# A change to a kernel

A Trainium2 kernel in raw Bass. Each change is traced through the code before it is run; then its result is given, and at the end why.

## The inputs

From the reference program:

~~~python
kernel_name = 'mk_vit_tower_postln_d1_tok_img256_r4_00bbb9'
~~~

The reference program's inputs, by name, type and shape:

~~~text
x: float32 [64, 64, 64, 1]
L0_tok_p_w: float32 [32, 3]
L0_tok_p_b: float32 [32]
L0_tok_fw: float32 [4, 2, 32, 32, 12, 12, 2]
L0_tok_w1_w: float32 [4, 32, 32]
L0_tok_w1_b: float32 [4, 32]
L0_tok_w2_w: float32 [4, 32, 32]
L0_tok_w2_b: float32 [4, 32]
L0_tok_q1_w: float32 [4, 32]
L0_tok_q1_b: float32 [4]
L0_tok_q2_w: float32 [1, 4]
L0_tok_q2_b: float32 [1]
L0_attn_Wq_comp: float32 [64, 64]
L0_attn_Wkv_comp: float32 [64, 64]
L0_attn_Wqc: float32 [64, 48]
L0_attn_Wqr: float32 [64, 16]
L0_attn_Wkc: float32 [64, 48]
L0_attn_Wkr: float32 [64, 16]
L0_attn_Wv: float32 [64, 64]
L0_ffn_router_w1: float32 [64, 32]
L0_ffn_router_b1: float32 [32]
L0_ffn_router_w2: float32 [32, 6]
L0_ffn_router_b2: float32 [6]
L0_ffn_expert_w1: float32 [6, 64, 64]
L0_ffn_expert_b1: float32 [6, 64]
L0_ffn_expert_w2: float32 [6, 64, 64]
L0_ffn_expert_b2: float32 [6, 64]
L0_ffn_expert_w3: float32 [6, 64, 64]
L0_ffn_expert_b3: float32 [6, 64]
~~~

## The kernel

This version passes the check below. Parts that the changes do not touch are left out, as marked.

~~~python
from contextlib import ExitStack
import numpy as np
import concourse.bass as bass
from concourse import mybir
F32 = mybir.dt.float32
F32R = mybir.dt.float32r
ALU = mybir.AluOpType
ACT = mybir.ActivationFunctionType
AX = mybir.AxisListType
B, S, C, L, NQ = 64, 64, 32, 4, 4
NKX, NKY = 24, 12
BP = B // 2
OG = C // 4
K6 = NKY // 2
PM = K6 * 2 * NKX
D, E, HID, RH = 64, 6, 64, 32
HR = 16
NEG = -3.0e38
LAYOUT = [("ident", 128), ("row_inv", 128), ("col_inv", 128), ("col_fwd", 64), ("row_fwd", 224),
          ("gx_part", 4), ("gy_row", 32), ("same", 16), ("rep", 128), ("pick_out", 128),
          ("gmodes", PM), ("quarter", 4), ("of_pair", BP),
          ("cos_q", 64), ("sin_q", 64), ("cos_k", 64), ("sin_k", 64), ("causal", 64), ("rank", 6), ("own", 16)]
AT = {}
for _name, _width in LAYOUT:
    AT[_name] = (sum(w for n, w in LAYOUT[:len(AT)]), _width)
NCONST = sum(w for _, w in LAYOUT)
def constants():
# ... lines 28 to 73 left out
    fields = np.stack([np.tile(grid[:, None], (1, S)), np.tile(grid[None], (S, 1)), np.ones((S, S))])
# ... lines 75 to 95 left out
    for n, m in (("cos", cos), ("sin", sin)):
        f[n + "_k"][:] = np.tile(m, (2, 1))
        f[n + "_q"][:] = np.tile(m, (2, 1)) / np.sqrt(D)
    f["causal"][:] = np.where(np.arange(64)[None] > (p % 64)[:, None], NEG, 0)
    f["rank"][:] = np.arange(E, 0, -1)
    f["own"][:] = p[:, None] // E == np.arange(16)
    return np.concatenate([f[n] for n, _ in LAYOUT], 1).astype(np.float32)
SMALL = [("px", 32), ("q1T", 4), ("w2n", L * 32), ("comps", 8), ("q1b", 1), ("q2", 1), ("q2b", 1),
         ("b1", L), ("w2b", L), ("WqcT", 64), ("WkvcT", 64), ("Wq", 64), ("Wqs", 64),
         ("Wk", 64), ("Wks", 64), ("Wv", 64), ("rw1", 32), ("rw2", 6), ("rb1", 1), ("rb2", 6),
         ("eb1", 3), ("eb2", 3), ("eb3", D)]
SAT = {}
for _name, _width in SMALL:
    SAT[_name] = (sum(w for n, w in SMALL[:len(SAT)]), _width)
NSMALL = sum(w for _, w in SMALL)
def program(nc, x, fw, w12, pT, small, ew, const, out):
    with ExitStack() as ctx:
        def sb(name, *shape, dtype=F32):
            return ctx.enter_context(nc.sbuf_tensor(name, [128, *shape], dtype))
        def sem(name):
            return ctx.enter_context(nc.semaphore(name))
        ps = ctx.enter_context(nc.psum_tensor("ps", [128, 8, 512], F32))
        cs = sb("cs", NCONST)
        sm = sb("sm", NSMALL)
        def K(name):
            a, w = AT[name]
            return cs[:, a:a + w]
        def W(name):
            a, w = SAT[name]
            return sm[:, a:a + w]
        H = sb("H", BP, K6, 2, NKX)
        Z = sb("Z", K6, NKX, BP, 2)
        G = sb("G", BP, 2, 4, 32)
        fws = sb("fws", K6 * NKX, 2, C)
        w1c = sb("w1c", 128)
        w2c = sb("w2c", 128)
        pbd = sb("pbd", 128)
        dc = sb("dc", K6, 2, NKX)
        qs_all = sb("qs_all", L, 2, 8, NQ)
        qs = sb("qs", 2, 8, NQ)
        Z1 = sb("Z1", K6, 2, 2, NKX)
        Zt = sb("Zt", OG, 2, 32, 2)
        V = sb("V", 2, OG, 128, dtype=F32R)
        ci = sb("ci", 2, 128, dtype=F32R)
        R = sb("R", 2, 32, 2, OG, 2)
        RT = sb("RT", 2, 2, 4, 2, 64)
        US = sb("US", OG, 128)
        U = sb("U", 2 * NKY, C)
        XS = sb("XS", NKY, 2, C)
        XT = sb("XT", PM)
        q1w2 = U[0:32, 0, 0:L * NQ]
        comp = sb("comp", 12)
        gxp = sb("gxp", 4)
        S0 = sb("S0", 4, 32)
        XN = R[:].rearrange("p a b c d e -> p (a b c d e)")
        XNT = RT[:].rearrange("p a b c d e -> p (a b c d e)")
        HC = Z1[:].rearrange("p a b c d -> p (a b c d)")[:, 0:PM]
        pb = Z1[:].rearrange("p a b c d -> p (a b c d)")[:, PM:PM + 128]
        PSEL = Z[:].rearrange("p a b c d -> p (a b c d)")[:, 0:BP * 128]
        load_s = sem("load_s")
        load_fw = sem("load_fw")
        load_w12 = sem("load_w12")
        load_p = sem("load_p")
        load_x = sem("load_x")
        load_xg = sem("load_xg")
        wr_zero = sem("wr_zero")
        w_neg = sem("w_neg")
        w1_neg = sem("w1_neg")
# ... lines 164 to 168 left out
        hc_ps = sem("hc_ps"); psel_ready = sem("psel_ready"); h0_ps = sem("h0_ps"); h0_sb = sem("h0_sb")
        g_init = sem("g_init")
        mix_pe = sem("mix_pe")
        z_act = sem("z_act"); z_dve = sem("z_dve")
        dc_ready = sem("dc_ready")
        h_whole = sem("h_whole")
        pe_w1 = sem("pe_w1"); pe_t = sem("pe_t"); pe_a = sem("pe_a"); pe_b = sem("pe_b")
        pe_c = sem("pe_c"); pe_tu = sem("pe_tu"); pe_d = sem("pe_d")
        pe_t2 = sem("pe_t2"); pe_w2 = sem("pe_w2"); pe_g = sem("pe_g")
        z1_re = sem("z1_re"); z1_im = sem("z1_im"); zt_0 = sem("zt_0"); zt_1 = sem("zt_1")
        v_first = sem("v_first"); v_rest = sem("v_rest")
        ci_first = sem("ci_first"); ci_rest = sem("ci_rest")
        r_ready = sem("r_ready"); us_ready = sem("us_ready"); rt_ready = sem("rt_ready"); u_ready = sem("u_ready")
        x_re = sem("x_re"); x_im = sem("x_im"); xt_ready = sem("xt_ready"); h_add = sem("h_add"); g_add = sem("g_add")
        stored = sem("stored")
        waited = sem("waited")
        tail_load = sem("tail_load")
        def r_part(h, q):
            return R[:].rearrange("p i g h o x -> p h o (i g) x")[:, h, 4 * q:4 * q + 4]
        def zt_copy(copy, half):
            src = ps[0:96, 4 + half, 0:384].rearrange("p (a g o) -> p g a o", g=2 * OG, o=2)
            return copy(Zt[0:96].rearrange("p g h a o -> p (g h) a o")[:, :, 12 * half:12 * half + 12, :], src)
        HB = (slice(0, 48), slice(64, 112))
        def xs_copy(copy, ri):
            return copy(XS[0:48, :, ri, :], ps[64 * ri:64 * ri + 48, 6, 0:384].rearrange("p (a c) -> p a c", c=C))
        block = ctx.enter_context(nc.Block())
        xg = x.rearrange("b (h t l z) (u y) o -> u z h l t b (y o)", h=2, t=8, l=2, u=2)
        Zf = Z[:].rearrange("p a b c d -> p (a b c d)")
        Hf = H[:].rearrange("p a b c d -> p (a b c d)")
        Ff = fws[:].rearrange("p a b c -> p (a b c)")
        NT = 16 * 128
        TOK, XTT, QT, KT = [Zf[:, NT * i:NT * i + NT] for i in range(4)]
        VT, PR, PT, Y1 = [Hf[:, NT * i:NT * i + NT] for i in range(4)]
        N1, N1T, T0, T1 = [Ff[:, NT * i:NT * i + NT] for i in range(4)]
        RHS = QT
        H1 = [KT[:, 512 * i:512 * i + 512] for i in range(3)]
        H2 = [VT[:, 512 * i:512 * i + 512] for i in range(3)]
        GP = PR[:, 0:1536]
        OUT = T0
# ... lines 208 to 224 left out
        T = {n: sem("t_" + n) for n in names}
        @block.sync
        def _(sp):
            sp.dma_start(XN.rearrange("p (b y) -> p b y", y=S), x.rearrange("(b i) x y o -> (i x) b (y o)", i=2)).then_inc(load_x, 16)
            sp.dma_start(cs[:], const).then_inc(load_s, 16)
            sp.dma_start(sm[:], small).then_inc(load_s, 16)
            sp.wait_ge(wr_zero, 1)
            for b in range(4):
                sp.dma_start(pbd[3 * b:3 * b + 3, 32 * b:32 * b + 32], pT).then_inc(load_p, 16)
            def layer_w12(l):
                for kyp in range(2):
                    for ri in range(2):
                        r = 64 * kyp + 32 * ri
                        sp.dma_start(w1c[r:r + 32, r:r + 32], w12[bass.ds(l, 1), 0, :, :].rearrange("a i o -> (a i) o")).then_inc(load_w12, 16)
                        sp.dma_start(w2c[r:r + 32, r:r + 32], w12[bass.ds(l, 1), 1, :, :].rearrange("a i o -> (a i) o")).then_inc(load_w12, 16)
            sp.dma_start(fws[:].rearrange("p a b c -> p (a b c)"), fw[0]).then_inc(load_fw, 16)
            layer_w12(0)
            with sp.Fori(0, L - 1) as l:
                sp.wait_ge(mix_pe, (l + 1) * 18)
                sp.dma_start(fws[:].rearrange("p a b c -> p (a b c)"), fw[bass.ds(l + 1, 1)].rearrange("a p n -> (a p) n")).then_inc(load_fw, 16)
                sp.wait_ge(pe_w2, (l + 1) * BP)
                layer_w12(l + 1)
            sp.wait_ge(mix_pe, L * 18)
            XG = fws[:].rearrange("p a b c -> p (a b c)")[:, 0:BP * 256].rearrange("p (b h l y) -> p h l b y", h=2, l=2, y=32)
            for q in range(NQ):
                for u in range(2):
                    for z in range(2):
                        for xh in range(2):
                            for xl in range(2):
                                r = 8 * u + 4 * z + q
                                sp.dma_start(XG[r:r + 113:16, xh, xl], xg[u, z, xh, xl]).then_inc(load_xg, 16)
            sp.wait_ge(T["zero"], 1)
            for e in range(E):
                r, q = slice(64 * (e % 2), 64 * (e % 2) + 64), 128 * (e // 2) + 64 * (e % 2)
                sp.dma_start(ew2[r, q:q + 64], ew[r, 384 + 64 * (e // 2):448 + 64 * (e // 2)]).then_inc(T["t_load"], 16)
                sp.dma_start(ew3[r, q:q + 64], ew[r, 576 + 64 * (e // 2):640 + 64 * (e // 2)]).then_inc(T["t_load"], 16)
            sp.wait_ge(pe_g, L * BP)
            sp.dma_start(ew1, ew[:, 0:384]).then_inc(T["t_load"], 16)
            od = out.rearrange("(h p i) x d -> p i x h d", p=2, i=2)
            ov = OUT.rearrange("p (h i d) -> p i h d", i=2, d=D)
            for n in range(8):
                i, j = n // 4, n % 4
                sp.wait_ge(T["y_sb"], n + 1)
                for p in range(2):
                    sp.dma_start(od[p, i][:, 4 * j:4 * j + 4], ov[64 * p:64 * p + 64, i, 4 * j:4 * j + 4]).then_inc(stored, 16)
            sp.wait_ge(stored, 16 * 16)
        @block.tensor
        def _(pe):
            mm = pe.matmul
            def own_wait():
                pe.sem_inc(waited, 1)
            pe.wait_ge(load_s, 32)
            for l in range(L):
                a = mm(ps[0:32, 0, 4 * l:4 * l + 4], W("w2n")[0:32, 32 * l:32 * l + 32], W("q1T")[0:32, :], start=True, stop=True)
            a.then_inc(setup_pe, 1)
            pe.wait_ge(setup_dve, 1)
            mm(ps[:, 1, 0:16], K("rep")[0:32, :], q1w2, start=True, stop=True)
            mm(ps[:, 2, 0:8], XT[0:32, 0:128], W("comps")[0:32, :], start=True, stop=True).then_inc(setup_pe, 1)
            for w, name in enumerate(("Wq", "Wqs", "Wk", "Wks", "Wv")):
                for i in range(2):
                    a = mm(ps[64 * i:64 * i + 64, 3, 64 * w:64 * w + 64], W("WqcT" if w < 2 else "WkvcT")[0:64, :], W(name)[0:64, :], start=True, stop=True)
            a.then_inc(T["w_ps"], 1)
            pe.wait_ge(load_x, 16)
            pe.wait_ge(setup_dve, 2)
            for j in range(4):
                for k in range(4):
                    c = 512 * j + 128 * k
                    a = pe.transpose(ps[:, j, 128 * k:128 * k + 128], XN[:, c:c + 128], K("ident"))
                a.then_inc(e_pe, 1)
            for j in range(4):
                pe.wait_ge((e_act, e_dve)[j % 2], j // 2 + 1)
                a = mm(ps[64 * (j % 2):64 * (j % 2) + 64, 4 + j // 2, :], K("col_fwd"), XNT[:, 512 * j:512 * j + 512], start=True, stop=True)
                if j % 2:
                    a.then_inc(e_pe, 1)
            for j in range(2):
                pe.wait_ge((e_act, e_dve)[j], 3)
                for k in range(4):
                    a = pe.transpose(ps[:, 6 + j, 128 * k:128 * k + 128], US[:, 4 * j + k, :], K("ident"))
                a.then_inc(e_pe, 1)
            pe.wait_ge(load_p, 64)
            mm(ps[:, 4, 0:PM], pbd[0:12, :], K("gmodes")[0:12, :], start=True, stop=True).then_inc(hc_ps, 1)
            pe.wait_ge(e_dve, 4)
            for j in range(2):
                a = mm(ps[0:112, 6, 0:384], K("row_fwd")[:, 112 * j:112 * j + 112],
                       U[:, NKY * j:NKY * j + NKY, :].rearrange("p a b -> p (a b)"), start=(j == 0), stop=(j == 1))
            a.then_inc(e_pe, 1)
            pe.wait_ge(e_dve, 5)
            pe.wait_ge(e_act, 4)
            xs = XS[0:48].rearrange("p (k a) b c -> p k (a b c)", a=2)
            for k in range(K6):
                a = pe.transpose(ps[:, 7, 48 * k:48 * k + 48], xs[:, k], K("ident")[0:48, 0:48])
            a.then_inc(e_pe, 1)
            pe.wait_ge(e_act, 5)
            pe.wait_ge(psel_ready, 1)
            for t in range(BP):
                if t >= 4:
                    pe.wait_ge(h0_sb, t - 3)
                mm(ps[:, t % 4, 0:PM], PSEL[:, 128 * t:128 * t + 128], XT[:, :], start=True, stop=True).then_inc(h0_ps, 1)
            def front(n, t):
                src = Z[:, :, :, bass.ds(t, 1), :]
                mm(ps[:, 4, 0:PM], w1c[:, :], src.rearrange("p k x a b -> p k (a b) x"), start=True, stop=True).then_inc(pe_w1, 1)
            def front_t(n):
                pe.wait_ge(z1_im, 4 * n + 4)
                for k in range(K6):
                    a = pe.transpose(ps[0:96, 4 + k // 3, 128 * (k % 3):128 * (k % 3) + 128],
                                     Z1[:, k].rearrange("p a b c -> p (a b c)"), K("ident"))
                a.then_inc(pe_t, 1)
            def front_a(n):
                pe.wait_ge(zt_0, n + 1)
                pe.wait_ge(zt_1, n + 1)
                for og in range(OG):
                    a = mm(ps[0:112, 4 + og // 4, 128 * (og % 4):128 * (og % 4) + 128],
                           Zt[0:96, og].rearrange("p h a b -> p (h a b)")[:, 0:112], K("row_inv")[0:96, :], start=True, stop=True)
                    if og % 4 == 3:
                        a.then_inc(pe_a, 1)
            def back1(n, q):
                for h in range(2):
                    pe.wait_ge(v_rest, 4 * n + 2 * q + h + 1)
                    if q == 1 and h == 1:
                        pe.wait_ge(g_add, n + 1)
                    for part in range(2):
                        a = mm(ps[:, 2 * q + h, :], ci[0:112, part, :],
                               V[0:112, h, 4 * q:4 * q + 4, :].rearrange("p a b -> p (a b)"), start=(part == 0), stop=(part == 1))
                    a.then_inc(pe_b, 1)
            def back2(n):
                pe.wait_ge(h_add, n + 1)
                for q in range(2):
                    pe.wait_ge(r_ready, 4 * n + 2 * q + 2)
                    own_wait()
                    for h in range(2):
                        a = mm(ps[64 * h:64 * h + 64, 6 + q, :], K("col_fwd"),
                               r_part(h, q), start=True, stop=True)
                    a.then_inc(pe_c, 1)
            def back3(n):
                for q in range(2):
                    pe.wait_ge(us_ready, 2 * n + q + 1)
                    for og in range(4):
                        a = pe.transpose(ps[:, 6 + q, 128 * og:128 * og + 128], US[:, 4 * q + og, :], K("ident"))
                    a.then_inc(pe_tu, 1)
            def back4(n):
                pe.wait_ge(u_ready, n + 1)
                for j in range(2):
                    a = mm(ps[0:112, 6, 0:384], K("row_fwd")[:, 112 * j:112 * j + 112],
                           U[:, NKY * j:NKY * j + NKY, :].rearrange("p a b -> p (a b)"), start=(j == 0), stop=(j == 1))
                a.then_inc(pe_d, 1)
            def grow(n):
                pe.wait_ge(rt_ready, 2 * n + 2)
                for v in range(2):
                    for xt in range(4):
                        a = mm(ps[32 * xt:32 * xt + 32, 3, 0:256], qs[:, v].rearrange("p a b -> p (a b)"),
                               RT[:, :, :, xt, v, :], start=(v == 0), stop=(v == 1))
                a.then_inc(pe_g, 1)
            def back5(n):
                pe.wait_ge(x_re, n + 1)
                pe.wait_ge(x_im, n + 1)
                own_wait()
                xs = XS[0:48].rearrange("p (k a) b c -> p k (a b c)", a=2)
                for k in range(K6):
                    a = pe.transpose(ps[:, 7, 48 * k:48 * k + 48], xs[:, k], K("ident")[0:48, 0:48])
                a.then_inc(pe_t2, 1)
            def back6(n):
                pe.wait_ge(xt_ready, n + 1)
                mm(ps[:, 6, 0:PM], w2c[:, :], XT[:, :], start=True, stop=True).then_inc(pe_w2, 1)
            with pe.Fori(0, L) as l:
                pe.wait_ge(h_whole, l + 1)
                pe.wait_ge(load_fw, l * 16 + 16)
                pe.wait_ge(w_neg, l * 2 + 2)
                for m in range(18):
# ... lines 393 to 395 left out
                    for s in range(8):
                        k, kxi = divmod(8 * m + s, NKX)
                        for kyp in range(2):
                            r = slice(64 * kyp, 64 * kyp + 64)
                            a = mm(ps[r, m % 4, 64 * s:64 * s + 64], fws[r, 8 * m + s].rearrange("p a b -> p (a b)"),
                                   H[r, :, k, :, kxi], start=True, stop=True)
                    a.then_inc(mix_pe, 1)
                pe.wait_ge(z_act, l * 9 + 9)
                pe.wait_ge(z_dve, l * 9 + 9)
                pe.wait_ge(q_cur, l + 1)
                pe.wait_ge(ci_rest, 1)
                pe.wait_ge(load_w12, l * 128 + 128)
                pe.wait_ge(w1_neg, l * 2 + 2)
# ... lines 409 to 436 left out
            for j in range(4):
# ... lines 438 to 449 left out
                a.then_inc(T["h_ps"], 1)
            def turn(j, bank0, src, ready, done):
                pe.wait_ge(ready, j + 1)
                for k in range(4):
                    c = 512 * j + 128 * k
                    a = pe.transpose(ps[:, bank0 + j, 128 * k:128 * k + 128], src[:, c:c + 128], K("ident"))
                a.then_inc(done, 1)
# ... lines 457 to 459 left out
            for j in range(4):
                if j >= 2:
                    pe.wait_ge(T["qk_mul"], 4 * j - 4)
                for w in range(4):
                    mm(ps[:, 4 * (j % 2) + w, :], wb[:, w, :], XTT[:, 512 * j:512 * j + 512], start=True, stop=True).then_inc(T["qk_ps"], 1)
            for j in range(4):
                pe.wait_ge(T["qk_mul"], 9 + j)
# ... lines 467 to 480 left out
            def values(j):
                pe.wait_ge(T["pt_sb"], j + 1)
                for k in range(4):
                    for i in range(2):
                        c = 512 * j + 128 * k + 64 * i
                        for p in range(2):
                            r = slice(64 * p, 64 * p + 64)
                            a = mm(ps[r, 4 + j, 128 * k + 64 * i:128 * k + 64 * i + 64], PT[r, c:c + 64], VT[r, c:c + 64], start=True, stop=True)
                a.then_inc(T["o_ps"], 1)
# ... lines 490 to 495 left out
            for j in range(4):
                if j < 3:
                    turn(j + 1, 0, N1, T["n1_sb"], T["nt_ps"])
                pe.wait_ge(T["nt_sb"], j + 1)
                mm(ps[0:64, 4 + j, :], wr1[:, :], N1T[:, 512 * j:512 * j + 512], start=True, stop=True).then_inc(T["rh_ps"], 1)
            pe.wait_ge(T["rh_sb"], 4)
            for g in range(16):
                a = mm(ps[:, 7, 12 * g:12 * g + 12], RHS[0:64, 128 * g:128 * g + 128], wr2[0:64].rearrange("p a b -> p (a b)"), start=True, stop=True)
            a.then_inc(T["lg_ps"], 1)
            pe.wait_ge(T["t_load"], 16 * 13)
            for n in range(8):
                i, j = n // 4, n % 4
                r = slice(64 * i, 64 * i + 64)
                for p in range(3):
                    m = 3 * n + p
                    if m >= 2:
                        pe.wait_ge(T["l1_sb"], m - 1)
                    mm(ps[:, m % 2, :], ew1[r, 128 * p:128 * p + 128], N1T[r, 512 * j:512 * j + 512], start=True, stop=True).then_inc(T["l1_ps"], 1)
                for p in range(3):
                    m = 3 * n + p
                    pe.wait_ge(T["l1_sb"], m + 1)
                    if m >= 2:
                        pe.wait_ge(T["l2_sb"], m - 1)
                    mm(ps[:, 2 + m % 2, :], ew2[:, 128 * p:128 * p + 128], H1[p], start=True, stop=True).then_inc(T["l2_ps"], 1)
                if n == 1:
                    pe.wait_ge(T["gate"], 1)
                    for k in range(2):
                        a = pe.transpose(ps[0:96, 7, 128 * k:128 * k + 128], gt[:, 0].rearrange("p a b -> p (a b)")[:, 96 * k:96 * k + 96], K("ident"))
                    a.then_inc(T["gt_ps"], 1)
                    pe.wait_ge(T["gt_sb"], 1)
                    pe.wait_ge(T["eb3_rdy"], 1)
                    for k in range(4):
                        if k:
                            pe.wait_ge(T["nb_sb"], k)
                        mm(ps[:, 7, :], gateT[:, 128 * (k // 2):128 * (k // 2) + 128], EB3[:, 512 * (k % 2):512 * (k % 2) + 512],
                           start=True, stop=True).then_inc(T["nb_ps"], 1)
                for p in range(3):
                    pe.wait_ge(T["l2_sb"], 3 * n + p + 1)
                    if n:
                        pe.wait_ge(T["l3_rd"], 3 * n - 2 + p)
                    for k in range(4):
                        a = mm(ps[:, 4 + p, 128 * k:128 * k + 128], H2[p][:, 128 * k:128 * k + 128], ew3[:, 128 * p:128 * p + 128],
                               start=True, stop=True)
                    a.then_inc(T["l3_ps"], 1)
        @block.scalar
        def _(act):
            cp = act.copy
            act.wait_ge(load_s, 32)
            cp(ci[:, 0, :], K("col_inv")).then_inc(ci_first, 1)
            for j in range(2):
                act.wait_ge(e_pe, 2 * j + 1)
                cp(XNT[:, 1024 * j:1024 * j + 512], ps[:, 2 * j, :]).then_inc(e_act, 1)
            act.wait_ge(e_pe, 5)
            cp(US[:, 0:4, :].rearrange("p a b -> p (a b)"), ps[:, 4, :]).then_inc(e_act, 1)
            act.wait_ge(e_pe, 9)
            xs_copy(act.copy, 1).then_inc(e_act, 1)
            act.wait_ge(e_pe, 10)
            cp(XT[:, :], ps[:, 7, 0:PM]).then_inc(e_act, 1)
            act.wait_ge(setup_dve, 2)
            cp(G[:].rearrange("p b i x y -> p (b i) (x y)"), S0[:].rearrange("p x y -> p (x y)").unsqueeze(1).to_broadcast([128, 2 * BP, 128])).then_inc(g_init, 1)
            act.wait_ge(load_fw, 16)
            for kyp in range(2):
                r = slice(64 * kyp + 32, 64 * kyp + 64)
                act.mul(fws[r, :, 0, :], fws[r, :, 0, :], -1.0).then_inc(w_neg, 1)
            def back_a(n):
                for q in range(2):
                    for h in range(2):
                        act.wait_ge(pe_b, 4 * n + 2 * q + h + 1)
                        act.activation(r_part(h, q), ps[:, 2 * q + h, :].rearrange("p (g a x) -> p g a x", g=4, x=2), ACT.Relu).then_inc(r_ready, 1)
            def back_b(n):
                for q in range(2):
                    act.wait_ge(pe_c, 2 * n + q + 1)
                    cp(US[:, 4 * q:4 * q + 4, :].rearrange("p a b -> p (a b)"), ps[:, 6 + q, :]).then_inc(us_ready, 1)
            def front_z(n):
                act.wait_ge(pe_t, n + 1)
                zt_copy(act.copy, 0).then_inc(zt_0, 1)
            def front_v(n):
                for q in range(2):
                    act.wait_ge(pe_a, 2 * n + q + 1)
                    for h in range(2):
                        cp(V[HB[h], h, 4 * q:4 * q + 4, :].rearrange("p a b -> p (a b)"), ps[HB[h], 4 + q, :]).then_inc(v_first, 1)
            def back_c(n):
                act.wait_ge(pe_d, n + 1)
                xs_copy(act.copy, 1).then_inc(x_im, 1)
                act.wait_ge(pe_t2, n + 1)
                cp(XT[:, :], ps[:, 7, 0:PM]).then_inc(xt_ready, 1)
            with act.Fori(0, L) as l:
                for m in range(0, 18, 2):
                    act.wait_ge(mix_pe, l * 18 + m + 1)
                    cp(Z[:].rearrange("p a b c d -> p (a b c d)")[:, 512 * m:512 * m + 512], ps[:, m % 4, :]).then_inc(z_act, 1)
                front_z(l * BP)
                front_v(l * BP)
                with act.Fori(0, BP - 1) as t:
                    n = l * BP + t
                    back_a(n)
                    back_b(n)
                    front_z(n + 1)
                    front_v(n + 1)
                    back_c(n)
                n = l * BP + (BP - 1)
                back_a(n)
                back_b(n)
                back_c(n)
            act.wait_ge(h_whole, L + 1)
            gf = G[:].rearrange("p a b c d -> p (a b c d)")
            act.wait_ge(T["relu_d"], 1)
            act.activation(gf[:, 6144:8192], gf[:, 6144:8192], ACT.Relu).then_inc(T["relu_a"], 1)
            for j in range(4):
                act.wait_ge(T["h_ps"], j + 1)
                act.activation(TOK[:, 512 * j:512 * j + 512], ps[:, 4 + j, :], ACT.Identity, bias=W("q2b")).then_inc(T["h_sb"], 1)
            for j in range(4):
                act.wait_ge(T["xt_ps"], j + 1)
                cp(XTT[:, 512 * j:512 * j + 512], ps[:, j, :]).then_inc(T["xt_sb"], 1)
            for j in range(4):
                act.wait_ge(T["v_ps"], j + 1)
                cp(VT[:, 512 * j:512 * j + 512], ps[:, j, :]).then_inc(T["v_sb"], 1)
            for j in range(4):
                act.wait_ge(T["s_sh"], j + 1)
                c = slice(512 * j, 512 * j + 512)
                act.activation(PR[:, c], T0[:, c], ACT.Exp).then_inc(T["p_exp"], 1)
            for j in range(4):
                act.wait_ge(T["pt_ps"], j + 1)
                cp(PT[:, 512 * j:512 * j + 512], ps[:, j, :]).then_inc(T["pt_sb"], 1)
            def ln_square(j):
                c = slice(512 * j, 512 * j + 512)
                act.wait_ge(T["ln_c"], j + 1)
                act.activation(T1[:, c], T0[:, c], ACT.Square).then_inc(T["ln_sq"], 1)
            def ln_root(j):
                g = slice(8 * j, 8 * j + 8)
                act.wait_ge(T["ln_v"], j + 1)
                act.activation(st[:, 2, g], st[:, 1, g], ACT.Sqrt).then_inc(T["ln_std"], 1)
# ... lines 627 to 631 left out
            for j in range(4):
                act.wait_ge(T["nt_ps"], j + 1)
                cp(N1T[:, 512 * j:512 * j + 512], ps[:, j, :]).then_inc(T["nt_sb"], 1)
            for j in range(4):
                act.wait_ge(T["rh_ps"], j + 1)
                act.activation(RHS[0:64, 512 * j:512 * j + 512], ps[0:64, 4 + j, :], ACT.Relu, bias=W("rb1")[0:64, :]).then_inc(T["rh_sb"], 1)
            def hidden(n):
                for p in range(3):
                    act.wait_ge(T["l1_ps"], 3 * n + p + 1)
                    act.activation(H1[p], ps[:, (3 * n + p) % 2, :], ACT.Relu, bias=W("eb1")[:, p:p + 1]).then_inc(T["l1_sb"], 1)
                for p in range(3):
                    act.wait_ge(T["l2_ps"], 3 * n + p + 1)
                    act.activation(H2[p], ps[:, 2 + (3 * n + p) % 2, :], ACT.Relu, bias=W("eb2")[:, p:p + 1]).then_inc(T["l2_sb"], 1)
# ... lines 645 to 650 left out
            act.wait_ge(T["gt_ps"], 1)
            cp(gateT, ps[0:96, 7, 0:256]).then_inc(T["gt_sb"], 1)
            for n in range(2, 8):
                hidden(n)
# ... lines 655 to 660 left out
        def _(ve):
            chain = [0]
            step = sem("ve_step")
            def then(ins):
                chain[0] += 1
                ins.then_inc(step, 1)
                ve.wait_ge(step, chain[0])
            tt, ts, cp = ve.tensor_tensor, ve.tensor_scalar, ve.tensor_copy
            ve.memset(dc[:], 0.0)
            ve.memset(Zt[:], 0.0)
            ve.memset(V[:].bitcast(F32), 0.0)
            ve.wait_ge(load_s, 32)
            cp(XT[0:32, 0:128].rearrange("p (a q) -> p a q", q=4), W("q1T")[0:32, :].unsqueeze(1).to_broadcast([32, 32, 4]))
            ve.wait_ge(ci_first, 1)
            tt(ci[:, 1, :], K("col_inv"), ci[:, 0, :], ALU.subtract).then_inc(ci_rest, 1)
            ve.wait_ge(setup_pe, 1)
            cp(q1w2, ps[0:32, 0, 0:16]).then_inc(setup_dve, 1)
            ve.wait_ge(setup_pe, 2)
            for l in range(L):
                tt(qs_all[:, l].rearrange("p v m q -> p (v m) q"), ps[:, 1, 4 * l:4 * l + 4].unsqueeze(1).to_broadcast([128, 16, 4]),
                   K("same").unsqueeze(2).to_broadcast([128, 16, 4]), ALU.mult)
            ve.wait_ge(T["w_ps"], 1)
            ve.wait_ge(wr_zero, 1)
            for i in range(2):
                r = slice(64 * i, 64 * i + 64)
                cp(wb[r, :, 64 * i:64 * i + 64], ps[r, 3, 0:320].rearrange("p (a b) -> p a b", a=5)).then_inc(T["w_rdy"], 1)
            then(cp(comp[:, 0:8], ps[:, 2, 0:8]))
            then(ve.reduce_sum(comp[:, 8:9], comp[:, 3:8], AX.X))
            then(tt(comp[:, 9:10], comp[:, 8:9], W("q1b"), ALU.add))
            then(ts(gxp[:, :], K("gx_part"), comp[:, 1:2], comp[:, 9:10], ALU.mult, ALU.add))
            for xr in range(4):
                a = ts(S0[:, xr, :], K("gy_row"), comp[:, 2:3], gxp[:, xr:xr + 1], ALU.mult, ALU.add)
            a.then_inc(setup_dve, 1)
            for j in range(2):
                ve.wait_ge(e_pe, 2 * j + 2)
                cp(XNT[:, 1024 * j + 512:1024 * j + 1024], ps[:, 2 * j + 1, :]).then_inc(e_dve, 1)
            ve.wait_ge(e_pe, 6)
            cp(US[:, 4:8, :].rearrange("p a b -> p (a b)"), ps[:, 5, :]).then_inc(e_dve, 1)
            dst = U[:].rearrange("p m (j h k o) -> p j h k o m", j=2, h=2, o=2)
            for j in range(2):
                ve.wait_ge(e_pe, 7 + j)
                src = ps[:, 6 + j, :].rearrange("p (k h m) -> p k h m", k=4, h=2)
                for h in range(2):
                    a = cp(dst[:, j, h], src[:, :, h, 0:48].rearrange("p k (o m) -> p k o m", o=2))
            a.then_inc(e_dve, 1)
            ve.wait_ge(hc_ps, 1)
            cp(HC, ps[:, 4, 0:PM])
            ve.wait_ge(e_pe, 9)
            xs_copy(cp, 0).then_inc(e_dve, 1)
            then(tt(pb.rearrange("p (a c) -> p a c", a=4), K("quarter").unsqueeze(2).to_broadcast([128, 4, 32]),
                    W("px").unsqueeze(1).to_broadcast([128, 4, 32]), ALU.mult))
# ... lines 712 to 714 left out
            for t in range(BP):
                ve.wait_ge(h0_ps, t + 1)
                tt(H[:, t].rearrange("p a b c -> p (a b c)"), ps[:, t % 4, 0:PM], HC, ALU.add).then_inc(h0_sb, 1)
            ve.wait_ge(g_init, 1)
            ve.wait_ge(h0_sb, BP)
            ve.sem_inc(g_add, 1)
            ve.sem_inc(h_add, 1)
            ve.sem_inc(h_whole, 1)
            def z1(n):
                ve.wait_ge(pe_w1, n + 1)
                tt(Z1[:, :, 0].rearrange("p k i x -> p k (i x)"), ps[:, 4, 0:PM].rearrange("p (k m) -> p k m", k=K6),
                   dc[:].rearrange("p k i x -> p k (i x)"), ALU.add).then_inc(z1_re, 1)
                ve.wait_ge(z1_re, n + 1)
                for kyp in range(2):
                    j0, j1 = slice(64 * kyp, 64 * kyp + 32), slice(64 * kyp + 32, 64 * kyp + 64)
                    cp(Z1[j1, :, 1].rearrange("p k i x -> p k (i x)"), Z1[j0, :, 0].rearrange("p k i x -> p k (i x)")).then_inc(z1_im, 1)
                    ts(Z1[j0, :, 1].rearrange("p k i x -> p k (i x)"), Z1[j1, :, 0].rearrange("p k i x -> p k (i x)"),
                       -1.0, None, ALU.mult).then_inc(z1_im, 1)
            def turn_r(n, i):
                if i == 0:
                    ve.wait_ge(r_ready, 4 * n + 4)
                ve.transpose(RT[:, i].rearrange("p a b c d -> p (a b c d)"), R[:, i].rearrange("p a b c d -> p (a b c d)")).then_inc(rt_ready, 1)
            def front_z(n):
                ve.wait_ge(pe_t, n + 1)
                zt_copy(cp, 1).then_inc(zt_1, 1)
            def front_v(n, q):
                for h in range(2):
                    ve.wait_ge(v_first, 4 * n + 2 * q + h + 1)
                    tt(V[HB[1 - h], h, 4 * q:4 * q + 4, :].rearrange("p a b -> p (a b)"), ps[HB[h], 4 + q, :],
                       V[HB[h], h, 4 * q:4 * q + 4, :].rearrange("p a b -> p (a b)"), ALU.subtract).then_inc(v_rest, 1)
            def back_u(n):
                for q in range(2):
                    ve.wait_ge(pe_tu, 2 * n + q + 1)
                    src = ps[:, 6 + q, :].rearrange("p (g h m) -> p g h m", g=4, h=2)
                    dst = U[:].rearrange("p m (g h o) -> p g h o m", g=OG, h=2)
                    for h in range(2):
                        ins = cp(dst[:, 4 * q:4 * q + 4, h], src[:, :, h, 0:48].rearrange("p g (o m) -> p g o m", o=2))
                ins.then_inc(u_ready, 1)
            def back_x(n):
                ve.wait_ge(pe_d, n + 1)
                xs_copy(cp, 0).then_inc(x_re, 1)
            def back_g(n, t):
                ve.wait_ge(pe_g, n + 1)
                gd = G[:, bass.ds(t, 1)].rearrange("p a i x y -> p (a i x y)")
                tt(gd, gd, ps[:, 3, 0:256], ALU.add).then_inc(g_add, 1)
            def back_h(n, t):
                ve.wait_ge(pe_w2, n + 1)
                hd = H[:, bass.ds(t, 1)].rearrange("p a k i x -> p (a k i x)")
                tt(hd, hd, ps[:, 6, 0:PM], ALU.add).then_inc(h_add, 1)
            with ve.Fori(0, L) as l:
                ve.wait_ge(h_whole, l + 1)
                ts(dc[:, 0, :, 0], W("b1")[:, bass.ds(l, 1)].to_broadcast([128, 2]), float(S), None, ALU.mult).then_inc(dc_ready, 1)
                for m in range(1, 18, 2):
                    ve.wait_ge(mix_pe, l * 18 + m + 1)
                    cp(Z[:].rearrange("p a b c d -> p (a b c d)")[:, 512 * m:512 * m + 512], ps[:, m % 4, :]).then_inc(z_dve, 1)
                ve.wait_ge(dc_ready, l + 1)
                z1(l * BP)
                front_z(l * BP)
                front_v(l * BP, 0)
                front_v(l * BP, 1)
                with ve.Fori(0, BP - 1) as t:
                    n = l * BP + t
                    z1(n + 1)
                    turn_r(n, 0)
                    front_z(n + 1)
                    back_u(n)
                    turn_r(n, 1)
                    front_v(n + 1, 0)
                    back_x(n)
                    back_g(n, t)
                    front_v(n + 1, 1)
                    back_h(n, t)
                n = l * BP + (BP - 1)
                turn_r(n, 0)
                turn_r(n, 1)
                back_u(n)
                back_x(n)
                back_g(n, BP - 1)
                back_h(n, BP - 1)
                ve.wait_ge(h_add, l * BP + BP + 1)
                hdc = H[0:32, :, 0, :, 0]
                ve.scalar_tensor_tensor(out=hdc, in0=W("w2b")[0:32, bass.ds(l, 1)].unsqueeze(2).to_broadcast([32, BP, 2]), scalar=float(S), in1=hdc,
                                        op0=ALU.mult, op1=ALU.add).then_inc(h_whole, 1)
            ve.wait_ge(h_whole, L + 1)
            gf = G[:].rearrange("p a b c d -> p (a b c d)")
            ve.wait_ge(load_xg, 16 * 64)
            c = slice(6144, 8192)
            ve.scalar_tensor_tensor(out=gf[:, c], in0=Ff[:, c], scalar=comp[:, 0:1], in1=gf[:, c], op0=ALU.mult, op1=ALU.add).then_inc(T["relu_d"], 1)
            b8 = [128, 8, 64]
            for j in range(4):
                c = slice(512 * j, 512 * j + 512)
                for w in range(4):
                    dst = (QT, T0, KT, T1)[w][:, c].rearrange("p (a b) -> p a b", b=64)
                    ve.wait_ge(T["qk_ps"], 4 * j + w + 1)
                    tt(dst, ps[:, 4 * (j % 2) + w, :].rearrange("p (a b) -> p a b", b=64),
                       K(("cos_q", "sin_q", "cos_k", "sin_k")[w]).unsqueeze(1).to_broadcast(b8), ALU.mult).then_inc(T["qk_mul"], 1)
            ve.wait_ge(T["qk_sb"], 8)
            for j in range(4):
# ... lines 813 to 816 left out
                then(ve.reduce_max(st[:, 0, 8 * j:8 * j + 8], t0, AX.X))
                tt(t0, t0, st[:, 0, 8 * j:8 * j + 8].unsqueeze(2).to_broadcast(b8), ALU.subtract).then_inc(T["s_sh"], 1)
            for j in range(4):
                c = slice(512 * j, 512 * j + 512)
# ... lines 821 to 825 left out
            def norm_1(j):
                c, g = slice(512 * j, 512 * j + 512), slice(8 * j, 8 * j + 8)
                y3, t3 = [v[:, c].rearrange("p (a b) -> p a b", b=64) for v in (Y1, T0)]
                ve.wait_ge(T["o_ps"], j + 1)
                then(tt(Y1[:, c], ps[:, 4 + j, :], TOK[:, c], ALU.add))
                then(ve.reduce_sum(st[:, 0, g], y3, AX.X))
                then(ts(st[:, 0, g], st[:, 0, g], 1.0 / D, None, ALU.mult))
                tt(t3, y3, st[:, 0, g].unsqueeze(2).to_broadcast(b8), ALU.subtract).then_inc(T["ln_c"], 1)
            def norm_2(j):
                g = slice(8 * j, 8 * j + 8)
                ve.wait_ge(T["ln_sq"], j + 1)
                then(ve.reduce_sum(st[:, 1, g], T1[:, 512 * j:512 * j + 512].rearrange("p (a b) -> p a b", b=64), AX.X))
                ts(st[:, 1, g], st[:, 1, g], 1.0 / D, 1e-5, ALU.mult, ALU.add).then_inc(T["ln_v"], 1)
            def norm_3(j):
                c, g = slice(512 * j, 512 * j + 512), slice(8 * j, 8 * j + 8)
                n3, t3 = [v[:, c].rearrange("p (a b) -> p a b", b=64) for v in (N1, T0)]
                ve.wait_ge(T["ln_std"], j + 1)
                then(ve.reciprocal(st[:, 3, g], st[:, 2, g]))
                tt(n3, t3, st[:, 3, g].unsqueeze(2).to_broadcast(b8), ALU.mult).then_inc(T["n1_sb"], 1)
# ... lines 845 to 858 left out
            def per_token(v):
                return v.unsqueeze(2).to_broadcast(b6)
# ... lines 861 to 863 left out
            then(ve.reduce_max(gm[:, 0], lg, AX.X))
            tt(lg, lg, per_token(gm[:, 0]), ALU.subtract).then_inc(T["lg_sh"], 1)
            ve.wait_ge(T["lg_exp"], 1)
            then(ve.reduce_sum(gm[:, 0], ex, AX.X))
            then(ve.reciprocal(gm[:, 1], gm[:, 0]))
            then(tt(pr, ex, per_token(gm[:, 1]), ALU.mult))
            def pick(p, best, sel):
                then(ve.reduce_max(best, p, AX.X))
                then(tt(tmp, p, per_token(best), ALU.is_equal))
                then(tt(tmp, tmp, rank, ALU.mult))
                then(ve.reduce_max(gm[:, 5], tmp, AX.X))
                then(tt(sel, tmp, per_token(gm[:, 5]), ALU.is_equal))
            pick(pr, gm[:, 0], sel1)
            then(ve.scalar_tensor_tensor(out=pr, in0=sel1, scalar=-2.0, in1=pr, op0=ALU.mult, op1=ALU.add))
            pick(pr, gm[:, 1], sel2)
            tt(gm[:, 2], gm[:, 1], gm[:, 0], ALU.subtract).then_inc(T["g_dif"], 1)
            ve.wait_ge(T["g_exp"], 1)
            then(ts(gm[:, 4], gm[:, 3], 1.0, None, ALU.add))
# ... lines 882 to 897 left out
            def out_3(n):
                i, j = n // 4, n % 4
                ve.wait_ge(T["lo_std"], n + 1)
                then(ve.reciprocal(so[:, 3, n], so[:, 2, n]))
                tt(ov[:, 4 * j:4 * j + 4, i], y1v[:, 4 * j:4 * j + 4, i], so[:, 3, n].unsqueeze(2).to_broadcast(b4), ALU.mult).then_inc(T["y_sb"], 1)
# ... lines 903 to 927 left out
        def _(po):
# ... lines 929 to 971 left out
            for j in range(3):
                c = slice(2048 * j, 2048 * j + 2048)
                po.tensor_scalar(Ff[:, c], Ff[:, c], comp[:, 0:1], None, ALU.mult).then_inc(T["relu_x"], 1)
                po.wait_ge(T["relu_x"], 2 * j + 1)
                po.wait_ge(g_add, (L - 1) * BP + 8 * (j + 1) + 1)
                po.tensor_tensor(gf[:, c], gf[:, c], Ff[:, c], ALU.add).then_inc(T["relu_x"], 1)
                po.wait_ge(T["relu_x"], 2 * j + 2)
# ... lines 979 to 989 left out
def kernel(**inputs):
# ... lines 991 to 1002 left out
    def put(name, v, r0=0):
        c, width = SAT[name]
        v = np.asarray(v).reshape(-1, width)
        small[r0:r0 + v.shape[0], c:c + width] = v
    put("px", np.tile(t["p_w"][:, 0], (128, 1)))
# ... lines 1008 to 1010 left out
    put("q1b", np.tile(t["q1_b"], 32))
    put("q2", np.tile(t["q2_w"][0], 32))
    put("q2b", np.tile(t["q2_b"], 128))
# ... lines 1014 to 1026 left out
    put("rb2", np.tile(ff["router_b2"], (128, 1)))
    put("eb1", ff["expert_b1"].reshape(3, 128).T)
    put("eb2", ff["expert_b2"].reshape(3, 128).T)
    put("eb3", np.tile(ff["expert_b3"], (16, 1)))
    e1 = np.tile(ff["expert_w1"].transpose(1, 0, 2).reshape(D, E * HID), (2, 1))
# ... lines 1032 to 1037 left out
    for name, v in arrays.items():
        v = np.ascontiguousarray(v)
        maps["in_" + name] = v
        args.append(nc.dram_tensor("in_" + name, v.shape, mybir.dt.from_np(v.dtype), kind="ExternalInput").ap())
    o = nc.dram_tensor("out_0", (B, S, S), F32, kind="ExternalOutput").ap()
# ... lines 1043 to 1046 left out
~~~

## The check

Each version is built for the chip and then run in the instruction-level simulator with its race detector on. The run must end, and the outputs must be finite and agree with the reference within bounds. A version can fail by a data race, a semaphore race, a deadlock, NaN or inf, wrong values, a read of memory that it has not written, or a refusal by the build. The simulator fills memory that was never written with NaN and refuses most reads of bytes that still belong to an earlier tile.

## Change 1, to the kernel above

~~~diff
--- before.py
+++ after.py
@@ -140,14 +140,16 @@
         R = sb("R", 2, 32, 2, OG, 2)
         RT = sb("RT", 2, 2, 4, 2, 64)
         US = sb("US", OG, 128)
-        U = sb("U", 2 * NKY, C)
+        U = [sb(name, 2 * NKY, C, dtype=F32R) for name in ("u_first", "u_rest")]
+        rf = sb("rf", 2, 224, dtype=F32R)
         XS = sb("XS", NKY, 2, C)
         XT = sb("XT", PM)
-        q1w2 = U[0:32, 0, 0:L * NQ]
+        q1w2 = Z1[0:32].rearrange("p a b c d -> p (a b c d)")[:, PM + 128:PM + 128 + L * NQ]
         comp = sb("comp", 12)
         gxp = sb("gxp", 4)
         S0 = sb("S0", 4, 32)
         XN = R[:].rearrange("p a b c d e -> p (a b c d e)")
+        UX = XN[:, 0:2 * NKY * BP].rearrange("p (m b) -> p m b", b=BP)
         XNT = RT[:].rearrange("p a b c d e -> p (a b c d e)")
         HC = Z1[:].rearrange("p a b c d -> p (a b c d)")[:, 0:PM]
         pb = Z1[:].rearrange("p a b c d -> p (a b c d)")[:, PM:PM + 128]
@@ -178,8 +180,8 @@
         z1_re = sem("z1_re"); z1_im = sem("z1_im"); zt_0 = sem("zt_0"); zt_1 = sem("zt_1")
         v_first = sem("v_first"); v_rest = sem("v_rest")
         ci_first = sem("ci_first"); ci_rest = sem("ci_rest")
-        r_ready = sem("r_ready"); us_ready = sem("us_ready"); rt_ready = sem("rt_ready"); u_ready = sem("u_ready")
-        x_re = sem("x_re"); x_im = sem("x_im"); xt_ready = sem("xt_ready"); h_add = sem("h_add"); g_add = sem("g_add")
+        r_ready = sem("r_ready"); us_ready = sem("us_ready"); rt_ready = sem("rt_ready"); u_first = sem("u_first"); u_rest = sem("u_rest")
+        x_ready = sem("x_ready"); xt_ready = sem("xt_ready"); h_add = sem("h_add"); g_add = sem("g_add")
         stored = sem("stored")
         waited = sem("waited")
         tail_load = sem("tail_load")
@@ -188,6 +190,9 @@
         def zt_copy(copy, half):
             src = ps[0:96, 4 + half, 0:384].rearrange("p (a g o) -> p g a o", g=2 * OG, o=2)
             return copy(Zt[0:96].rearrange("p g h a o -> p (g h) a o")[:, :, 12 * half:12 * half + 12, :], src)
+        def u_parts(q, h):
+            src = ps[:, 6 + q, :].rearrange("p (g h m) -> p g h m", g=4, h=2)[:, :, h, 0:48].rearrange("p g (o m) -> p g o m", o=2)
+            return src, [u[:].rearrange("p m (g h o) -> p g h o m", g=OG, h=2)[:, 4 * q:4 * q + 4, h] for u in U]
         HB = (slice(0, 48), slice(64, 112))
         def xs_copy(copy, ri):
             return copy(XS[0:48, :, ri, :], ps[64 * ri:64 * ri + 48, 6, 0:384].rearrange("p (a c) -> p a c", c=C))
@@ -306,7 +311,7 @@
             pe.wait_ge(e_dve, 4)
             for j in range(2):
                 a = mm(ps[0:112, 6, 0:384], K("row_fwd")[:, 112 * j:112 * j + 112],
-                       U[:, NKY * j:NKY * j + NKY, :].rearrange("p a b -> p (a b)"), start=(j == 0), stop=(j == 1))
+                       UX[:, NKY * j:NKY * j + NKY, :].rearrange("p a b -> p (a b)"), start=(j == 0), stop=(j == 1))
             a.then_inc(e_pe, 1)
             pe.wait_ge(e_dve, 5)
             pe.wait_ge(e_act, 4)
@@ -359,13 +364,14 @@
                 for q in range(2):
                     pe.wait_ge(us_ready, 2 * n + q + 1)
                     for og in range(4):
-                        a = pe.transpose(ps[:, 6 + q, 128 * og:128 * og + 128], US[:, 4 * q + og, :], K("ident"))
+                        a = pe.transpose(ps[:, 6 + q, 128 * og:128 * og + 112], US[0:112, 4 * q + og, :], K("ident")[0:112, 0:112])
                     a.then_inc(pe_tu, 1)
             def back4(n):
-                pe.wait_ge(u_ready, n + 1)
+                pe.wait_ge(u_rest, 4 * n + 4)
                 for j in range(2):
-                    a = mm(ps[0:112, 6, 0:384], K("row_fwd")[:, 112 * j:112 * j + 112],
-                           U[:, NKY * j:NKY * j + NKY, :].rearrange("p a b -> p (a b)"), start=(j == 0), stop=(j == 1))
+                    for f, u in ((0, 0), (1, 0), (0, 1)):
+                        a = mm(ps[0:112, 6, 0:384], rf[:, f, 112 * j:112 * j + 112],
+                               U[u][:, NKY * j:NKY * j + NKY, :].rearrange("p a b -> p (a b)"), start=(j == f == u == 0), stop=(j == 1 and u == 1))
                 a.then_inc(pe_d, 1)
             def grow(n):
                 pe.wait_ge(rt_ready, 2 * n + 2)
@@ -375,8 +381,7 @@
                                RT[:, :, :, xt, v, :], start=(v == 0), stop=(v == 1))
                 a.then_inc(pe_g, 1)
             def back5(n):
-                pe.wait_ge(x_re, n + 1)
-                pe.wait_ge(x_im, n + 1)
+                pe.wait_ge(x_ready, 2 * n + 2)
                 own_wait()
                 xs = XS[0:48].rearrange("p (k a) b c -> p k (a b c)", a=2)
                 for k in range(K6):
@@ -541,7 +546,8 @@
         def _(act):
             cp = act.copy
             act.wait_ge(load_s, 32)
-            cp(ci[:, 0, :], K("col_inv")).then_inc(ci_first, 1)
+            cp(ci[:, 0, :], K("col_inv"))
+            cp(rf[:, 0, :], K("row_fwd")).then_inc(ci_first, 1)
             for j in range(2):
                 act.wait_ge(e_pe, 2 * j + 1)
                 cp(XNT[:, 1024 * j:1024 * j + 512], ps[:, 2 * j, :]).then_inc(e_act, 1)
@@ -569,6 +575,12 @@
             def front_z(n):
                 act.wait_ge(pe_t, n + 1)
                 zt_copy(act.copy, 0).then_inc(zt_0, 1)
+            def back_u(n):
+                for q in range(2):
+                    act.wait_ge(pe_tu, 2 * n + q + 1)
+                    for h in range(2):
+                        src, (first, rest) = u_parts(q, h)
+                        cp(first, src).then_inc(u_first, 1)
             def front_v(n):
                 for q in range(2):
                     act.wait_ge(pe_a, 2 * n + q + 1)
@@ -576,7 +588,8 @@
                         cp(V[HB[h], h, 4 * q:4 * q + 4, :].rearrange("p a b -> p (a b)"), ps[HB[h], 4 + q, :]).then_inc(v_first, 1)
             def back_c(n):
                 act.wait_ge(pe_d, n + 1)
-                xs_copy(act.copy, 1).then_inc(x_im, 1)
+                for ri in range(2):
+                    xs_copy(act.copy, ri).then_inc(x_ready, 1)
                 act.wait_ge(pe_t2, n + 1)
                 cp(XT[:, :], ps[:, 7, 0:PM]).then_inc(xt_ready, 1)
             with act.Fori(0, L) as l:
@@ -590,11 +603,13 @@
                     back_a(n)
                     back_b(n)
                     front_z(n + 1)
+                    back_u(n)
                     front_v(n + 1)
                     back_c(n)
                 n = l * BP + (BP - 1)
                 back_a(n)
                 back_b(n)
+                back_u(n)
                 back_c(n)
             act.wait_ge(h_whole, L + 1)
             gf = G[:].rearrange("p a b c d -> p (a b c d)")
@@ -672,7 +687,8 @@
             ve.wait_ge(load_s, 32)
             cp(XT[0:32, 0:128].rearrange("p (a q) -> p a q", q=4), W("q1T")[0:32, :].unsqueeze(1).to_broadcast([32, 32, 4]))
             ve.wait_ge(ci_first, 1)
-            tt(ci[:, 1, :], K("col_inv"), ci[:, 0, :], ALU.subtract).then_inc(ci_rest, 1)
+            tt(ci[:, 1, :], K("col_inv"), ci[:, 0, :], ALU.subtract)
+            tt(rf[:, 1, :], K("row_fwd"), rf[:, 0, :], ALU.subtract).then_inc(ci_rest, 1)
             ve.wait_ge(setup_pe, 1)
             cp(q1w2, ps[0:32, 0, 0:16]).then_inc(setup_dve, 1)
             ve.wait_ge(setup_pe, 2)
@@ -696,7 +712,7 @@
                 cp(XNT[:, 1024 * j + 512:1024 * j + 1024], ps[:, 2 * j + 1, :]).then_inc(e_dve, 1)
             ve.wait_ge(e_pe, 6)
             cp(US[:, 4:8, :].rearrange("p a b -> p (a b)"), ps[:, 5, :]).then_inc(e_dve, 1)
-            dst = U[:].rearrange("p m (j h k o) -> p j h k o m", j=2, h=2, o=2)
+            dst = UX.rearrange("p m (j h k o) -> p j h k o m", j=2, h=2, o=2)
             for j in range(2):
                 ve.wait_ge(e_pe, 7 + j)
                 src = ps[:, 6 + j, :].rearrange("p (k h m) -> p k h m", k=4, h=2)
@@ -744,15 +760,10 @@
                        V[HB[h], h, 4 * q:4 * q + 4, :].rearrange("p a b -> p (a b)"), ALU.subtract).then_inc(v_rest, 1)
             def back_u(n):
                 for q in range(2):
-                    ve.wait_ge(pe_tu, 2 * n + q + 1)
-                    src = ps[:, 6 + q, :].rearrange("p (g h m) -> p g h m", g=4, h=2)
-                    dst = U[:].rearrange("p m (g h o) -> p g h o m", g=OG, h=2)
+                    ve.wait_ge(u_first, 4 * n + 2 * q + 2)
                     for h in range(2):
-                        ins = cp(dst[:, 4 * q:4 * q + 4, h], src[:, :, h, 0:48].rearrange("p g (o m) -> p g o m", o=2))
-                ins.then_inc(u_ready, 1)
-            def back_x(n):
-                ve.wait_ge(pe_d, n + 1)
-                xs_copy(cp, 0).then_inc(x_re, 1)
+                        src, (first, rest) = u_parts(q, h)
+                        tt(rest, src, first, ALU.subtract).then_inc(u_rest, 1)
             def back_g(n, t):
                 ve.wait_ge(pe_g, n + 1)
                 gd = G[:, bass.ds(t, 1)].rearrange("p a i x y -> p (a i x y)")
@@ -780,7 +791,6 @@
                     back_u(n)
                     turn_r(n, 1)
                     front_v(n + 1, 0)
-                    back_x(n)
                     back_g(n, t)
                     front_v(n + 1, 1)
                     back_h(n, t)
@@ -788,7 +798,6 @@
                 turn_r(n, 0)
                 turn_r(n, 1)
                 back_u(n)
-                back_x(n)
                 back_g(n, BP - 1)
                 back_h(n, BP - 1)
                 ve.wait_ge(h_add, l * BP + BP + 1)
~~~

### Trace

1. Hunks, in order.
 - `U` (one F32 tensor of 24×32) becomes two F32R tensors, `u_first` and `u_rest`. `rf` (2×224, F32R) is new. `q1w2` moves into `Z1`. `UX` is a view of `XN`, which is `R`.
 - Semaphores `u_ready`, `x_re`, `x_im` go; `u_first`, `u_rest`, `x_ready` come.
 - `u_parts` is new (PSUM banks 6 and 7).
 - The embedding matmul reads `UX`.
 - `back3` transposes 112 partitions. `back4` does six F32R matmuls in bank 6 after `u_rest` 4n+4. `back5` waits for `x_ready` 2n+2.
 - ACT writes `rf[:, 0]`, gains `back_u`, and does both `xs_copy` calls.
 - DVE writes `rf[:, 1]`, its `back_u` now subtracts, and `back_x` is removed.

2. Space. Growth is 3072 B for the second U plus 1792 B for `rf`, 4864 B in all. The printed tensors before the change add up to 50216 fp32 per partition, or 200864 B: `cs` 1646, `sm` 746, three of 9216, `G` 8192, the 2048-wide `V`, `R`, `RT`, and the small ones. After it they are 205728 B. The Trainium skill gives about 208 KiB usable, leaving about 7,100 B. `wb` (5×128, 2560 B if allocated by itself) and the router weights are declared in left-out lines. With them the sum would be near 208.6 kB, still under. It cannot be closed exactly.

3. `q1w2`. Offset PM+128 = 416, length 16, ends at 432 of the 576 in `Z1`. `HC` holds 0:288 and `pb` 288:416, so nothing overlaps. DVE writes it after `setup_pe` 1 and PE reads it after `setup_dve` 1. The first overwrite is `z1`, which waits for `pe_w1`, a later matmul on the same PE; matmuls complete in program order.

4. Does `UX` destroy live `XN`? It takes 24·32 = 768 of 2048 elements. The x transposes are the first four `e_pe` increments; DVE writes `UX` only after `e_pe` 7. The printed readers of `XN` are then finished. PE reads `UX` after `e_dve` 4 (two `XNT` copies, one `US`, one for `UX`: four). `R` is next written by `back_a`, behind `pe_b`, which PE issues long after. The factors also fit: j·h·k·o = 2·2·4·2 = 32 = BP.

5. `rf` and `ci`. The copy into `ci[:, 0]` loses its increment, and `ci_first` now sits on the following `rf` copy. DVE's `tt(ci[:, 1, :]...)` needs the first copy done. ACT is a strict FIFO with one streaming datapath, and the later instruction's completion covers the earlier one; nothing in the second depends on the first. The same holds for `ci_rest` on the second subtraction. PE reaches `rf` only after `pe.wait_ge(ci_rest, 1)` in the layer body, so both halves are written. The DVE operands all start at partition 0, so no quadrant difference arises.

6. `back3`. `US[0:112, ...]` is [112, 128], identity 112×112, output [128, 112]. Readers take columns 128g + 64h + 0:48; for h = 1 that is 64..111, the last written column. Columns 112..127 are stale but unread.

7. `back4`. `j == f == u == 0` is true only for j=0, f=0, u=0. The six terms are rf0·u0, rf1·u0, rf0·u1 for j = 0 and 1. Only the residual product is dropped, so precision is close to fp32. All operands are F32R; output 112×384 fits one bank. `U[u]` is fully written: g 0..7, h, o cover 32 columns, m covers 24, on 128 partitions.

8. Counts for u. Per n, ACT adds 4 to `u_first` and DVE 4 to `u_rest`. n=0: DVE q=0 waits 2, q=1 waits 4, PE waits 4. n=1: 6, 8, 8. Last n=127: 510, 512, 512. The tail call with n = l·BP+31 continues the count on both engines. Each semaphore has one producer.

9. Bank conflicts in 6 and 7. PE writes bank 6 (q=0), then bank 7. ACT reads 6 after `pe_tu` 2n+1, then 7 after 2n+2. DVE reads 6 after both ACT reads of 6 (`u_first` 4n+2), and 7 after 4n+4. ACT then goes to `front_v`, banks 4 and 5. `back4` overwrites bank 6 only after `u_rest` 4n+4. `back5` writes bank 7 later still.

10. Reuse of the U halves. ACT rewrites `u_first` at n+1 after its own `back_c(n)` wait on `pe_d` n+1. That increment follows PE's wait on `u_rest`, so PE's and DVE's reads are both behind it. DVE rewrites `u_rest` after `u_first` of n+1, which inherits that order.

11. Removed `back_x`. Its wait on `pe_d` goes with it. Who relied on it? `back_g` waits for `pe_g` and touches bank 3; `back_h` waits for `pe_w2`, whose matmul follows `xt_ready`. ACT's two bank-6 reads precede `xt_ready`, so `back6` cannot overwrite early. `x_ready` is 2 per n, matching 2n+2. `XS` for n+1 is written after `pe_d` of n+1, behind `back5(n)` on PE.

12. Does the new ACT order deadlock? The PE order in the loop is left out. ACT now needs `pe_tu(n)` before `front_v(n+1)`. The old DVE order already held `front_v(n+1)`'s `v_rest` behind `back_u(n)`, so PE could not need `v_rest` before `pe_tu(n)`. `pe_tu(n)` needs `us_ready`, from ACT's earlier `back_b`. If `front_a(n+1)` is issued first, its `zt_0` and `zt_1` come from steps before `back_u` on both engines. No cycle appears in the printed lines.

13. Operand rules: `tt(rest, src, first)` has one PSUM input and an SBUF F32R output, as the `V` subtraction has, and three free dims. An SBUF tensor and a semaphore both bear the name `u_first` (and `u_rest`); the Trainium skill does not say whether that matters.

14. Weighing. No fault followed from the traced lines. The riskiest new access is the double read of banks 6 and 7 by ACT and DVE, closed by `ve.wait_ge(u_first, 4 * n + 2 * q + 2)` and `pe.wait_ge(u_rest, 4 * n + 4)`. What stays open is space and the shared names. A pass is the forecast.

Verdict before the run: it passes the check (chance of passing: 82 in 100).

### Result

The version passed the check.

## Why change 1 passed

A near version failed with a data race:

~~~text
PsumBankConflict: PSUM bank conflict (core 0): DVE READ(ps) and the earlier Activation READ(ps) both use PSUM bank 6, partitions 0-31, and nothing orders them: the earlier instruction is Activation instruction #33 and engine DVE is only synchronized with Activation instructions through #32.
Prior Instruction I-1655 : ACT TensorCopy out=[dt.float32r@u_first_set+2:[[768, 128], [4, 4], [1, 2], [32, 24]]] in=[dt.float32@ps_set+3136:[[4096, 128], [128, 4], [1, 48]]]  update:S[u_first]++1
[cut]
~~~

From that version to this one:

~~~diff
--- before.py
+++ after.py
@@ -761,6 +761,6 @@
             def back_u(n):
                 for q in range(2):
+                    ve.wait_ge(u_first, 4 * n + 2 * q + 2)
                     for h in range(2):
-                        ve.wait_ge(u_first, 4 * n + 2 * q + h + 1)
                         src, (first, rest) = u_parts(q, h)
                         tt(rest, src, first, ALU.subtract).then_inc(u_rest, 1)
~~~

The place most likely to break is the new double read of PSUM banks 6 and 7: ACT copies `first` out of each bank, and DVE reads the same bank again for `tt(rest, src, first, ALU.subtract)`. Per bank ACT makes two copies, h=0 and h=1, each adding 1 to `u_first`. The line `ve.wait_ge(u_first, 4 * n + 2 * q + 2)` makes DVE wait for both before its first read. At n=0 that is 2 for bank 6 and 4 for bank 7.

The near version waited inside the h loop for `4 * n + 2 * q + h + 1`. At n=0, q=0, h=0 that is 1, so `first` was ready for h=0 while ACT could still be reading the h=1 columns. The message names this copy: input offset 3136 = 6·512 + 64 is bank 6, h=1, and DVE was synchronized only through Activation #32, not #33. The data dependence held; the bank did not.

The rule is stated by the message, and the Trainium skill supports it: ScalarE-read with VectorE-read on one bank × quadrant raised a collision on 20 of 20 executes, disjoint columns included. So the near version would likely harm a chip run (not run).

PE's overwrite of bank 6 is held by `pe.wait_ge(u_rest, 4 * n + 4)`.

The trace in hindsight. Step 9 decided it: "DVE reads 6 after both ACT reads of 6 (`u_first` 4n+2)", which is the ordering the near version lacked; step 8's counts (2 and 4, 6 and 8, 510 and 512) recount correctly. Step 2's printed sum of 50216 words also recounts, but its "near 208.6 kB" and the `wb` size rested on left-out declarations. Step 12 rested on the left-out PE loop order. The pass settles, for the build and simulator, three open doubts: space, deadlock, and a tensor and a semaphore sharing the names `u_first` and `u_rest`.

To carry over. When a second engine starts reading a PSUM bank × quadrant that another engine reads piece by piece, check that its wait covers every piece in that bank × quadrant, not just the one whose result it consumes, since two reads of disjoint columns there still collide.
